# A change to a kernel

A Trainium2 kernel in raw Bass. Each change is traced through the code before it is run; then its result is given, and at the end why.

## The inputs

From the reference program:

~~~python
kernel_name = 'mk_adj_resnorm_d2_adj_r2_d7da6c'
~~~

The reference program's inputs, by name, type and shape:

~~~text
x: float32 [128, 64, 384]
adj: float32 [128, 64, 64]
L0_gnn_wq: float32 [384, 384]
L0_gnn_bq: float32 [384]
L0_gnn_wk: float32 [384, 384]
L0_gnn_bk: float32 [384]
L0_gnn_wv: float32 [384, 384]
L0_gnn_bv: float32 [384]
L0_gnn_wo: float32 [384, 384]
L0_gnn_bo: float32 [384]
L0_gnn_w1: float32 [384, 1536]
L0_gnn_b1: float32 [1536]
L0_gnn_w2: float32 [1536, 384]
L0_gnn_b2: float32 [384]
L0_gnn_alpha1: float32 [384]
L0_gnn_gamma1: float32 [384]
L0_gnn_alpha2: float32 [384]
L0_gnn_gamma2: float32 [384]
L1_gnn_Wq: float32 [384, 384]
L1_gnn_Wk: float32 [384, 384]
L1_gnn_Wv: float32 [384, 384]
L1_gnn_bv: float32 [384]
L1_gnn_Wo: float32 [384, 384]
L1_gnn_bo: float32 [384]
~~~

## The kernel

This version passes the check below. Parts that the changes do not touch are left out, as marked.

~~~python
from contextlib import ExitStack
import concourse.bass as bass
from concourse import mybir
F32 = mybir.dt.float32
F32R = mybir.dt.float32r
ALU = mybir.AluOpType
ACT = mybir.ActivationFunctionType
AX_X = mybir.AxisListType.X
P = 128
GRAPHS, NODES, D = 128, 64, 384
TOKENS = GRAPHS * NODES
TILES = 2
GROUP = TILES * P
GB = GROUP // NODES
NG = TOKENS // GROUP
KT = D // P
H0, H1 = 8, 12
DH0, DH1 = D // H0, D // H1
F = 1536
FC = F // P
FP = FC // 2
RING = 3
EPS_RMS, EPS_LN = 1e-6, 1e-5
ROOT = float(D) ** -0.5
SCALE0, SCALE1 = float(DH0) ** -0.5, float(D) ** -0.5
def head_blocks(heads):
    dh = D // heads
    blocks, span = [], []
    for t in range(KT):
        own = [h for h in range(heads) if h * dh < (t + 1) * P and (h + 1) * dh > t * P]
        span.append((len(blocks), len(blocks) + len(own), own[0]))
        blocks += [(t, h) for h in own]
    return blocks, span
BLOCKS0, SPAN0 = head_blocks(H0)
BLOCKS1, SPAN1 = head_blocks(H1)
NB0, NB1 = len(BLOCKS0), len(BLOCKS1)
def wait(eng, sem, value):
    if not isinstance(value, int) or value > 0:
        eng.wait_ge(sem, value)
def layer0(nc, block, sem, x, xT, adj, w, w_next, x2, shared):
    VW = DH0 + 1
    VE = H0 // 2 * VW
    with ExitStack() as ctx:
        def sb(name, shape, dt=F32):
            return ctx.enter_context(nc.sbuf_tensor(name, shape, dt))
        bank = [ctx.enter_context(nc.psum_tensor(f"a_bank{i}", [P, 512], F32)) for i in range(8)]
        A, B, ACC = bank[0:3], bank[3:6], bank[6:8]
        wide = {"wq": D, "wk": D, "wv": 2 * VE, "wo": D, "w1": F, "w2": D}
        tall = {n: FC if n == "w2" else KT for n in wide}
        W = {n: [sb(f"a_{n}_{s}", [P, tall[n], wide[n]], F32R) for s in ("hi", "lo")] for n in ("w1", "w2")}
        attn_W, ident = shared["W"], shared["ident"]
        for n in ("wq", "wk", "wv", "wo"):
            W[n] = [part[:, :, 0:wide[n]] for part in attn_W[n]]
        rows = {n: sb(f"a_{n}", [P, D]) for n in ("bo", "alpha1", "gamma1", "b2", "alpha2", "gamma2")}
        bv = sb("a_bv", [P, 2, H0 // 2, VW])
        mask = sb("a_mask", [P, NB0])
        kbias = sb("a_kbias", [P, NB0])
        bq, bk, b1 = sb("a_bq", [P, KT]), sb("a_bk", [P, KT]), sb("a_b1", [P, FC])
        half, eps_rms, eps_ln = (shared[n] for n in ("half", "eps_rms", "eps_ln"))
        sizes = [("xt_raw", KT * GROUP), ("x_bo", TILES * D), ("x_res", TILES * D),
                 ("q", KT * GROUP), ("k_blocks", GB * NB0 * NODES), ("v_nat", TILES * 2 * VE),
# ... lines 62 to 64 left out
        work = sb("a_work", [P, sum(n for _, n in sizes)])
# ... lines 66 to 69 left out
        STAGE_AT = sum(n for name, n in sizes[:[name for name, _ in sizes].index("q")])
# ... lines 71 to 90 left out
        zsum, nmean, nmean_c = (sb(f"a_{n}", [P, TILES]) for n in ("zsum", "nmean", "nmean_c"))
        bias_loaded, const_loaded, row_set = sem("bias_loaded"), sem("const_loaded"), sem("row_set")
        xt_loaded, x_loaded, res_loaded, adj_loaded, x2_stored = (
            sem(n) for n in ("xt_loaded", "x_loaded", "res_loaded", "adj_loaded", "x2_stored"))
        v_swapped = [sem(f"v_swapped{t}") for t in range(TILES)]
        stage_set, pairs_zeroed = sem("stage_set"), sem("pairs_zeroed")
        qk_mm, v_mm, s_mm, pt_mm, pv_mm, ct_mm, o_mm, x1t_mm, f1_mm, f2_mm = (
            sem(n) for n in ("qk_mm", "v_mm", "s_mm", "pt_mm", "pv_mm", "ct_mm", "o_mm", "x1t_mm", "f1_mm", "f2_mm"))
# ... lines 99 to 101 left out
        w_lo, kbias_set, xt_lo, k_done, x1t_lo, v_done, hid_lo, biased, maxed, shifted, rden_done, ctx_done = (
            sem(n) for n in ("w_lo", "kbias_set", "xt_lo", "k_done", "x1t_lo", "v_done", "hid_lo", "biased", "maxed",
                             "shifted", "rden_done", "ctx_done"))
# ... lines 105 to 111 left out
        SLOT = KT * 2 * shared["VE1"]
        first = [(n, w[n], attn_W[n], 0, KT, wide[n], i) for i, n in enumerate(("wq", "wk", "wv", "wo"))]
        SPARE_AT = sum(n for name, n in sizes[:[name for name, _ in sizes].index("x1")])
        spare = [work[:, SPARE_AT + i * 512:SPARE_AT + (i + 1) * 512] for i in range(6)]
        second = [("w1", w["w1"], t, c, 512) for t in range(KT) for c in range(0, F, 512)]
        second += [("w2", w["w2"], t, 0, D) for t in range(FC)]
        third = [(n, w_next[m], attn_W[n], 0, KT, 2 * shared["VE1"] if n == "wv" else D, i)
                 for i, (n, m) in enumerate(zip(("wq", "wk", "wv", "wo"), ("Wq", "Wk", "Wv", "Wo")))]
        first_loaded = [sem(f"first_loaded{i}") for i in range(4)]
        second_loaded = [sem(f"second_loaded{i}") for i in range(len(spare))]
        third_loaded = [sem(f"third_loaded{i}") for i in range(4)]
        second_hi, second_lo, second_end, third_hi, third_lo, third_set = (
            sem(n) for n in ("second_hi", "second_lo", "second_end", "third_hi", "third_lo", "third_set"))
        def stage(piece):
            return work[:, STAGE_AT + piece[6] * SLOT:STAGE_AT + piece[6] * SLOT + KT * piece[5]]
        def load_piece(sp, piece, loaded, dh):
            name, dram, _, t, k, cols, _ = piece
            src = dram.rearrange("(t p) c -> p t c", p=P)
            dst = stage(piece).rearrange("p (k c) -> p k c", k=KT)
            if name != "wv":
                sp.dma_start(dst, src).then_inc(loaded, 16)
                return
            dst = stage(piece).rearrange("p (k r h c) -> p k r h c", k=KT, r=2, c=dh + 1)
            src = src.rearrange("p k (h r d) -> p k r h d", r=2, d=dh)
            for kk in range(KT):
                for r in range(2):
                    sp.dma_start(dst[:, kk, r, :, 0:dh], src[:, kk, r]).then_inc(loaded, 16)
        def pieces_of(piece):
            return 16 * (2 * KT if piece[0] == "wv" else 1)
        def halves(piece, s):
            return piece[2][s][:, :, 0:piece[5]]
        def part(i, s):
            name, _, t, c, n = second[i]
            return W[name][s][:, t, c:c + n]
        SECOND = (range(0, 6), range(6, 9), range(9, 12), range(12, 15), range(15, len(second)))
        END = SECOND[-1][0]
        N_BIAS = 3 + 2
        N_CONST = 4 + len(rows) + 2
        last = {}
        @block.sync
        def _(sp):
            def load_xt(g):
                wait(sp, xt_lo, g)
                for k in range(KT):
                    sp.dma_start(xt_raw[:, k * GROUP:(k + 1) * GROUP], xT[k, g]).then_inc(xt_loaded, 16)
            def load_adj(g):
                wait(sp, biased, TILES * g)
                sp.dma_start(adj_in[:], adj[g]).then_inc(adj_loaded, 16)
            def load_x(g):
                wait(sp, y1_done, TILES * g)
                sp.dma_start(x_bo, x[g]).then_inc(x_loaded, 16)
            def load_res(g):
                wait(sp, z_done, TILES * g)
                sp.dma_start(x_res, x[g]).then_inc(res_loaded, 16)
            def swap_v(g, t):
                a, b = TILES * t, TILES * t + 1
                sp.wait_ge(v_done, TILES * g + t + 1)
                sp.dma_start(v_pairs[64:P, a, VE:2 * VE], v_nat[0:64, t, VE:2 * VE]).then_inc(v_swapped[t], 16)
                sp.dma_start(v_pairs[0:64, b, 0:VE], v_nat[64:P, t, 0:VE]).then_inc(v_swapped[t], 16)
            def store(g):
                sp.wait_ge(x2_done, TILES * (g + 1))
                sp.dma_start(x2[g], z).then_inc(x2_stored, 16)
            def load_row(dst, name):
                sp.dma_start(dst[:], w[name].rearrange("(a d) -> a d", a=1).broadcast_to([P, D])).then_inc(const_loaded, 16)
            def load_bv(row, name, dh, heads, loaded):
                src = w[name].rearrange("(a h r d) -> a r h d", a=1, r=2, d=dh)
                for r in range(2):
                    sp.dma_start(row[:, r, :, 0:dh], src[:, r].broadcast_to([P, heads // 2, dh])).then_inc(loaded, 16)
            load_xt(0)
            for i in range(2):
                load_piece(sp, first[i], first_loaded[i], DH0)
            for dst, name in ((bq, "bq"), (bk, "bk"), (mask, "mask0")):
                sp.dma_start(dst[:], w[name]).then_inc(bias_loaded, 16)
            sp.wait_ge(stage_set, 1)
            load_piece(sp, first[2], first_loaded[2], DH0)
            sp.wait_ge(row_set, 1)
            load_bv(bv, "bv", DH0, H0, bias_loaded)
            load_piece(sp, first[3], first_loaded[3], DH0)
            load_adj(0)
            for dst, name in ((ident, "ident"), (shared["mask"], "mask1"), (b1, "b1")):
                sp.dma_start(dst[:], w[name]).then_inc(const_loaded, 16)
            load_x(0)
            load_row(shared["bo"], "bo1")
            for name in rows:
                load_row(rows[name], name)
            load_bv(shared["bv"], "bv1", DH1, H1, const_loaded)
            def load_second(parts):
                for i in parts:
                    _, dram, t, c, n = second[i]
                    s = i % len(spare)
                    if i >= len(spare):
                        sp.wait_ge(second_lo, i - len(spare) + 1)
                    sp.dma_start(spare[s][:, 0:n], dram[t * P:(t + 1) * P, c:c + n]).then_inc(second_loaded[s], 16)
            def load_third():
                sp.wait_ge(third_set, 1)
                for i, piece in enumerate(third):
                    load_piece(sp, piece, third_loaded[i], DH1)
            def step(g, att=True, ffn=True, late=True, more=True):
                if att:
                    if more:
                        load_xt(g + 1)
                    if not ffn:
                        load_second(range(0, SECOND[2][0]))
                    for t in range(TILES):
                        swap_v(g, t)
                    if not ffn:
                        load_second(range(SECOND[2][0], len(second)))
                    if more:
                        load_adj(g + 1)
                elif ffn:
                    load_third()
                if late:
                    store(g - 2)
                if ffn:
                    load_res(g - 1)
                if att and more:
                    load_x(g + 1)
            step(0, ffn=False, late=False)
            step(1, late=False)
            with sp.Fori(2, NG - 1) as g:
                step(g)
            step(NG - 1, more=False)
            step(NG, att=False)
            last["sync"] = lambda: store(NG - 1)
        @block.tensor
        def _(pe):
            def mm3(out, lhs, rhs, first, last):
                for n, (a, b) in enumerate(((0, 0), (1, 0), (0, 1))):
                    r = pe.matmul(out, lhs[a], rhs[b], start=first and n == 0, stop=last and n == 2)
                return r
            def qk(g):
                wait(pe, xt_lo, g + 1)
                for u in range(3):
                    if isinstance(g, int) and g == 0:
                        pe.wait_ge(w_lo, 1 if u == 0 else 2)
                    if isinstance(g, int) and g == 1:
                        pe.wait_ge(*((q_done, u + 1) if u < 2 else (k_done, 1)))
                    elif not isinstance(g, int) or g > 1:
                        pe.wait_ge(silu_done, FP * (g - 1) - 2 + u)
                    for s in range(2):
                        m = 2 * u + s
                        n, m = ("wq", m) if m < KT else ("wk", m - KT)
                        for k in range(KT):
                            r = mm3(A[u][:, s * GROUP:(s + 1) * GROUP],
                                    [W[n][j][:, k, m * P:(m + 1) * P] for j in range(2)],
                                    [xt[j][:, k, :] for j in range(2)], k == 0, k == KT - 1)
                    r.then_inc(qk_mm, 1)
            def values(g, t, ffn):
                if isinstance(g, int) and g == 0:
                    pe.wait_ge(w_lo, 3)
                if t == 0:
                    wait(pe, ctxt_lo, TILES * g)
                elif ffn:
                    pe.wait_ge(x1t_lo, TILES * (g - 1) + 1)
                out = B[2 if t == 0 else 0]
                for k in range(KT):
                    r = mm3(out[:, 0:2 * VE], [xt[j][:, k, t * P:(t + 1) * P] for j in range(2)],
                            [W["wv"][j][:, k, :] for j in range(2)], k == 0, k == KT - 1)
                r.then_inc(v_mm, 1)
# ... lines 271 to 288 left out
            def turn_p(g, t):
                if isinstance(g, int) and g == 0:
                    pe.wait_ge(const_loaded, 16 * N_CONST)
                pe.wait_ge(exp_done, TILES * g + t + 1)
                if t == 0:
                    pe.wait_ge(v_done, TILES * g + 2)
                for h in range(H0 // 2):
                    r = pe.transpose(B[2 * t][:, h * P:(h + 1) * P], prob[:, t, h * P:(h + 1) * P], ident[:])
                r.then_inc(pt_mm, 1)
            def pv(g, t):
# ... lines 299 to 312 left out
            def turn_ctx(g, t):
                pe.wait_ge(ctx_done, TILES * g + t + 1)
                if t == 1:
                    pe.wait_ge(pt_done, TILES * g + 2)
                for k in range(KT):
                    r = pe.transpose(B[1 + t][:, k * P:(k + 1) * P], ctxt[:, t, k * P:(k + 1) * P], ident[:])
                r.then_inc(ct_mm, 1)
            def attn_out(g, t):
                if isinstance(g, int) and g == 0:
                    pe.wait_ge(w_lo, 4)
                pe.wait_ge(ctxt_lo, TILES * g + t + 1)
                if t == 0:
                    pe.wait_ge(ctx_done, TILES * g + 2)
                for k in range(KT):
                    r = mm3(B[t][:, 0:D], [ctx_t[j][:, t, k * P:(k + 1) * P] for j in range(2)],
                            [W["wo"][j][:, k, :] for j in range(2)], k == 0, k == KT - 1)
                r.then_inc(o_mm, 1)
            def turn_x1(f, t):
                pe.wait_ge(x1_done, TILES * f + t + 1)
                for k in range(KT):
                    r = pe.transpose(B[t][:, k * P:(k + 1) * P], x1[:, t, k * P:(k + 1) * P], ident[:])
                r.then_inc(x1t_mm, 1)
            def ffn1(f, p, att):
                if isinstance(f, int) and f == 0 and p == 0:
                    pe.wait_ge(second_lo, END)
                    pe.wait_ge(second_end, len(second) - END)
                if p == 0:
                    pe.wait_ge(x1t_lo, TILES * (f + 1))
# ... lines 341 to 351 left out
            def ffn2(f, p):
                pe.wait_ge(hid_lo, FP * f + p + 1)
                if p == 0:
                    wait(pe, y2_done, TILES * f)
                for s in range(2):
                    for t in range(TILES):
                        c = s * GROUP + t * P
                        r = mm3(ACC[t][:, 0:D], [hid[j][:, p % RING, c:c + P] for j in range(2)],
                                [W["w2"][j][:, 2 * p + s, :] for j in range(2)],
                                p == 0 and s == 0, p == FP - 1 and s == 1)
                r.then_inc(f2_mm, 1)
# ... lines 363 to 414 left out
        def _(act):
            def high(piece, loaded, done):
                act.wait_ge(loaded, pieces_of(piece))
                act.activation(halves(piece, 0), stage(piece).rearrange("p (k c) -> p k c", k=KT), ACT.Copy).then_inc(done, 1)
            def second_high(i):
                act.wait_ge(second_loaded[i % len(spare)], 16 * (i // len(spare) + 1))
                act.activation(part(i, 0), spare[i % len(spare)][:, 0:second[i][4]], ACT.Copy).then_inc(second_hi, 1)
            def split_x(g):
                act.wait_ge(xt_loaded, 16 * KT * (g + 1))
                wait(act, v_mm, TILES * g)
                act.activation(xt[0][:].rearrange("p k n -> p (k n)"), xt_raw, ACT.Copy).then_inc(xt_hi, 1)
            def take_q(g):
                wait(act, s_mm, TILES * g)
                act.wait_ge(qk_mm, 3 * g + 1)
                for m in range(2):
                    r = act.activation(q[:, m, :], A[0][:, m * GROUP:(m + 1) * GROUP], ACT.Identity, bias=bq[:, m:m + 1])
                r.then_inc(q_done, 1)
                act.wait_ge(qk_mm, 3 * g + 2)
                act.activation(q[:, 2, :], A[1][:, 0:GROUP], ACT.Identity, bias=bq[:, 2:3])
                for b in range(*SPAN0[0][:2]):
                    r = act.activation(k_blocks[:, :, b, :], A[1][:, GROUP:2 * GROUP].rearrange("p (g n) -> p g n", g=GB),
                                       ACT.Identity, bias=kbias[:, b:b + 1], scale=mask[:, b:b + 1])
                r.then_inc(q_done, 1)
            def keep_v(g, t):
                a, b = TILES * t, TILES * t + 1
                act.wait_ge(v_done, TILES * g + t + 1)
                act.activation(v_pairs[0:64, a, 0:VE], v_nat[0:64, t, 0:VE], ACT.Copy)
                act.activation(v_pairs[64:P, b, VE:2 * VE], v_nat[64:P, t, VE:2 * VE], ACT.Copy).then_inc(v_kept, 1)
            def x1t_high(f, t):
                act.wait_ge(x1t_mm, TILES * f + t + 1)
                wait(act, f1_mm, FP * f)
                act.activation(x1_t[0][:, :, t * P:(t + 1) * P], B[t][:, 0:D].rearrange("p (k n) -> p k n", k=KT),
                               ACT.Copy).then_inc(x1t_hi, 1)
            def hidden(f, p):
                act.wait_ge(f1_mm, FP * f + p + 1)
                wait(act, hid_lo, FP * f + p - 1)
                for s in range(2):
                    m = 2 * p + s
                    r = act.activation(silu[:, p % 2, s * GROUP:(s + 1) * GROUP], A[p % 3][:, s * GROUP:(s + 1) * GROUP],
                                       ACT.Silu, bias=b1[:, m:m + 1])
                r.then_inc(silu_done, 1)
                act.wait_ge(silu_done, FP * f + p + 1)
                wait(act, f2_mm, FP * f + p + 1 - RING)
                act.activation(hid[0][:, p % RING, :], silu[:, p % 2, :], ACT.Copy).then_inc(hid_hi, 1)
            def exp(g, t):
                act.wait_ge(shifted, TILES * g + t + 1)
                act.activation(prob[:, t, :], prob[:, t, :], ACT.Exp).then_inc(exp_done, 1)
            def take_pt(g, t):
                act.wait_ge(pt_mm, TILES * g + t + 1)
                wait(act, pv_mm, TILES * (g - 1) + t + 1)
                act.activation(pt[:, t, :], B[2 * t][:, :], ACT.Copy).then_inc(pt_done, 1)
            def ctxt_high(g, t):
                act.wait_ge(ct_mm, TILES * g + t + 1)
                wait(act, o_mm, TILES * (g - 1) + t + 1)
                act.activation(ctx_t[0][:, t, :], B[1 + t][:, 0:D], ACT.Copy).then_inc(ctxt_hi, 1)
            def square(src, done, out, result, n, t, junk, bias=0.0):
                act.wait_ge(done, n)
                act.activation(junk, src[:, t, :], ACT.Square, bias=bias, scale=ROOT, accum_out=out[:, t:t + 1]).then_inc(result, 1)
            def mean_square(f):
                for t in range(TILES):
                    square(z, y2_done, ssq2, sq2_done, TILES * f + t + 1, t, silu[:, t, 0:D])
            def variance(e):
                for t in range(TILES):
                    square(z, mean_done, ssq3, sq3_done, 2 * (e + 1), t, ctxt[:, t, :], bias=nmean_c[:, t:t + 1])
            high(first[0], first_loaded[0], w_hi)
            split_x(0)
            for i in range(1, 4):
                high(first[i], first_loaded[i], w_hi)
            act.wait_ge(bias_loaded, 16 * N_BIAS)
            act.wait_ge(kbias_set, 1)
            def step(g, att=True, ffn=True, late=True, more=True):
                f, e = g - 1, g - 2
                fresh = att and not ffn
                if att:
                    take_q(g)
                if ffn:
                    for t in range(TILES):
                        x1t_high(f, t)
                if late:
                    variance(e)
                if ffn:
                    hidden(f, 0)
                if fresh:
                    for i in SECOND[0]:
                        second_high(i)
                    act.wait_ge(pairs_zeroed, 1)
                if att:
                    for t in range(TILES):
                        keep_v(g, t)
                if ffn:
                    hidden(f, 1)
                if fresh:
                    split_x(g + 1)
                    for i in SECOND[1]:
                        second_high(i)
                if att:
                    for t in range(TILES):
                        exp(g, t)
                if fresh:
                    for i in SECOND[2]:
                        second_high(i)
                if ffn:
                    hidden(f, 2)
                if att:
                    for t in range(TILES):
                        take_pt(g, t)
                if ffn:
                    for p in (3, 4):
                        if not att:
                            high(third[p - 3], third_loaded[p - 3], third_hi)
                        hidden(f, p)
                if fresh:
                    for i in SECOND[3]:
                        second_high(i)
                elif att and more:
                    split_x(g + 1)
                if att:
                    for t in range(TILES):
                        ctxt_high(g, t)
                elif ffn:
                    high(third[2], third_loaded[2], third_hi)
                if ffn:
                    hidden(f, 5)
                if fresh:
                    for i in SECOND[4]:
                        second_high(i)
                    act.wait_ge(const_loaded, 16 * N_CONST)
                if att:
                    for t in range(TILES):
                        square(x1, y1_done, ssq1, sq1_done, TILES * g + t + 1, t, ctxt[:, t, :])
                elif ffn:
                    high(third[3], third_loaded[3], third_hi)
                if ffn and att:
                    mean_square(f)
            step(0, ffn=False, late=False)
            step(1, late=False)
            with act.Fori(2, NG - 1) as g:
                step(g)
            step(NG - 1, more=False)
            step(NG, att=False)
            last["scalar"] = (lambda: mean_square(NG - 1), lambda: variance(NG - 1))
        @block.vector
        def _(dve):
            dve.memset(bv[:], 1.0)
            dve.memset(shared["bv"][:], 1.0).then_inc(row_set, 1)
            dve.memset(stage(first[2]), 0.0).then_inc(stage_set, 1)
            def low(piece, hi, count, done):
                dve.wait_ge(hi, count)
                dve.tensor_tensor(halves(piece, 1), stage(piece).rearrange("p (k c) -> p k c", k=KT),
                                  halves(piece, 0).bitcast(F32), ALU.subtract).then_inc(done, 1)
            def split_second(i):
                dve.wait_ge(second_hi, i + 1)
                dve.tensor_tensor(part(i, 1), spare[i % len(spare)][:, 0:second[i][4]], part(i, 0).bitcast(F32),
                                  ALU.subtract).then_inc(second_end, 1)
            def split_x(g):
                dve.wait_ge(xt_hi, g + 1)
                dve.tensor_tensor(xt[1][:].rearrange("p k n -> p (k n)"), xt_raw,
                                  xt[0][:].bitcast(F32).rearrange("p k n -> p (k n)"), ALU.subtract).then_inc(xt_lo, 1)
            def take_k(g):
                dve.wait_ge(qk_mm, 3 * g + 3)
                wait(dve, s_mm, TILES * g)
                for k in (1, 2):
                    for b in range(*SPAN0[k][:2]):
                        r = dve.tensor_scalar(k_blocks[:, :, b, :],
                                              A[2][:, (k - 1) * GROUP:k * GROUP].rearrange("p (g n) -> p g n", g=GB),
                                              bk[:, k:k + 1], mask[:, b:b + 1], ALU.add, ALU.mult)
                r.then_inc(k_done, 1)
            def x1t_low(f, t):
                dve.wait_ge(x1t_hi, TILES * f + t + 1)
                hi, lo = (x1_t[j][:, :, t * P:(t + 1) * P] for j in range(2))
                dve.tensor_tensor(lo, B[t][:, 0:D].rearrange("p (k n) -> p k n", k=KT), hi.bitcast(F32),
                                  ALU.subtract).then_inc(x1t_lo, 1)
            def take_v(g, t):
                dve.wait_ge(v_mm, TILES * g + t + 1)
                wait(dve, v_swapped[t], 32 * g)
                wait(dve, v_kept, TILES * (g - 1) + t + 1)
                wait(dve, pv_mm, TILES * (g - 1) + t + 1)
                dve.tensor_tensor(v_nat[:, t, :], B[2 if t == 0 else 0][:, 0:2 * VE],
                                  bv[:].rearrange("p r h c -> p (r h c)"), ALU.add).then_inc(v_done, 1)
            def hidden_low(f, p):
                dve.wait_ge(hid_hi, FP * f + p + 1)
                dve.tensor_tensor(hid[1][:, p % RING, :], silu[:, p % 2, :], hid[0][:, p % RING, :].bitcast(F32),
                                  ALU.subtract).then_inc(hid_lo, 1)
# ... lines 598 to 611 left out
            def take_ctx(g, t):
                o = B[1 - t][:, 0:2 * VE].rearrange("p (h c) -> p h c", c=VW)
                dve.wait_ge(pv_mm, TILES * g + t + 1)
                dve.reciprocal(rden[:, t, :], o[:, :, DH0]).then_inc(rden_done, 1)
                dve.wait_ge(rden_done, TILES * g + t + 1)
                wait(dve, ct_mm, TILES * (g - 1) + t + 1)
                dve.tensor_tensor(ctxt[:, t, :].rearrange("p (h c) -> p h c", h=H0), o[:, :, 0:DH0],
                                  rden[:, t, :].unsqueeze(2).broadcast_to([P, H0, DH0]), ALU.mult).then_inc(ctx_done, 1)
            def ctxt_low(g, t):
                dve.wait_ge(ctxt_hi, TILES * g + t + 1)
                dve.tensor_tensor(ctx_t[1][:, t, :], B[1 + t][:, 0:D], ctx_t[0][:, t, :].bitcast(F32),
                                  ALU.subtract).then_inc(ctxt_lo, 1)
            def take_y1(g, t):
                dve.wait_ge(o_mm, TILES * g + t + 1)
                if t == 0:
                    dve.wait_ge(xbo_done, g + 1)
                wait(dve, x1t_mm, TILES * (g - 1) + t + 1)
                wait(dve, x1b2_done, TILES * (g - 1) + t + 1)
                dve.tensor_tensor(x1[:, t, :], B[t][:, 0:D], x_bo[:, t, :], ALU.add).then_inc(y1_done, 1)
            def scale_x1(g, t):
                dve.wait_ge(rstd1_done, g + 1)
                dve.scalar_tensor_tensor(out=x1[:, t, :], in0=x1[:, t, :], scalar=rstd1[:, t:t + 1], in1=rows["alpha1"][:],
                                         op0=ALU.mult, op1=ALU.mult).then_inc(x1_scaled, 1)
            def take_y2(f, t):
                dve.wait_ge(f2_mm, FP * (f + 1))
                dve.wait_ge(x1b2_done, TILES * f + t + 1)
                if t == 0:
                    wait(dve, x2_stored, 16 * f)
                dve.tensor_tensor(z[:, t, :], ACC[t][:, 0:D], x1_b2[:, t, :], ALU.add).then_inc(y2_done, 1)
            def rms_norm(e):
                dve.wait_ge(rstd2_done, e + 1)
                for t in range(TILES):
                    dve.scalar_tensor_tensor(out=z[:, t, :], in0=z[:, t, :], scalar=rstd2[:, t:t + 1],
                                             in1=rows["alpha2"][:], op0=ALU.mult, op1=ALU.mult).then_inc(z_scaled, 1)
                dve.wait_ge(xres_done, e + 1)
                for t in range(TILES):
# ... lines 648 to 653 left out
            def layer_norm(e):
                dve.wait_ge(rstd3_done, e + 1)
                for t in range(TILES):
                    dve.tensor_scalar(z[:, t, :], z[:, t, :], nmean[:, t:t + 1], rstd3[:, t:t + 1],
                                      ALU.add, ALU.mult).then_inc(x2_done, 1)
            low(first[0], w_hi, 1, w_lo)
            split_x(0)
            for i in range(1, 4):
                low(first[i], w_hi, i + 1, w_lo)
            dve.wait_ge(bias_loaded, 16 * N_BIAS)
            dve.wait_ge(w_lo, len(first))
            for k in range(KT):
                b0, b1_, _h = SPAN0[k]
                r = dve.tensor_scalar(kbias[:, b0:b1_], mask[:, b0:b1_], bk[:, k:k + 1], None, ALU.mult)
            r.then_inc(kbias_set, 1)
            def step(g, att=True, ffn=True, late=True, more=True):
# ... lines 670 to 686 left out
                if fresh:
                    split_x(g + 1)
                if att:
                    for t in range(TILES):
# ... lines 691 to 704 left out
                if att and more and not fresh:
                    split_x(g + 1)
                if att:
                    for t in range(TILES):
# ... lines 709 to 713 left out
                if fresh:
                    for i in SECOND[-1]:
                        split_second(i)
                    dve.wait_ge(second_lo, END)
                    dve.wait_ge(second_end, len(second) - END)
                    dve.wait_ge(const_loaded, 16 * N_CONST)
                if att:
                    for t in range(TILES):
# ... lines 722 to 739 left out
        def _(pool):
# ... lines 741 to 743 left out
            pool.wait_ge(half_set, 3)
            pool.wait_ge(w_lo, len(first))
            pool.memset(v["v_pairs"], 0.0).then_inc(pairs_zeroed, 1)
            def split_second(i):
                pool.wait_ge(second_hi, i + 1)
                pool.tensor_tensor(part(i, 1), spare[i % len(spare)][:, 0:second[i][4]], part(i, 0).bitcast(F32),
                                   ALU.subtract).then_inc(second_lo, 1)
            def add_row(tensor, row, t):
                return pool.tensor_tensor(tensor[:, t, :], tensor[:, t, :], rows[row][:], ALU.add)
            def bias_x(g):
                pool.wait_ge(x_loaded, 16 * (g + 1))
                for t in range(TILES):
                    r = add_row(x_bo, "bo", t)
                r.then_inc(xbo_done, 1)
            def bias_res(e):
                pool.wait_ge(res_loaded, 16 * (e + 1))
                for t in range(TILES):
                    r = add_row(x_res, "gamma2", t)
                r.then_inc(xres_done, 1)
            def root(g, mean_sq, ready, ms, ms_done, eps, out, done):
                pool.wait_ge(ready, TILES * (g + 1))
                pool.tensor_tensor(ms[:], mean_sq[:], eps[:], ALU.add).then_inc(ms_done, 1)
                pool.wait_ge(ms_done, g + 1)
                pool.tensor_tensor(out[:], ms[:], half[:], ALU.pow).then_inc(done, 1)
            def step(g, att=True, ffn=True, late=True, more=True):
# ... lines 769 to 773 left out
                if att and not ffn:
                    for i in range(SECOND[2][0]):
                        split_second(i)
                    pool.wait_ge(const_loaded, 16 * N_CONST)
                if att:
                    bias_x(g)
                if att and not ffn:
                    for i in range(SECOND[2][0], END):
                        split_second(i)
                if att:
# ... lines 784 to 789 left out
                if att:
                    for t in range(TILES):
                        pool.wait_ge(x1_done, TILES * g + t + 1)
                        wait(pool, y2_done, TILES * (g - 1) + t + 1)
                        pool.tensor_tensor(x1_b2[:, t, :], x1[:, t, :], rows["b2"][:], ALU.add).then_inc(x1b2_done, 1)
            step(0, ffn=False, late=False)
            step(1, late=False)
# ... lines 797 to 801 left out
    return last, {"f1_mm": (f1_mm, FP * NG), "silu_done": (silu_done, FP * NG), "y2_done": (y2_done, TILES * NG),
                  "third_lo": (third_lo, len(third)), "x2_stored": x2_stored}
def layer1(nc, block, sem, x2, adj, out, shared, last, free):
    VW = DH1 + 1
    VE = H1 // 2 * VW
    S = H1 * NODES
    with ExitStack() as ctx:
        def sb(name, shape, dt=F32):
            return ctx.enter_context(nc.sbuf_tensor(name, shape, dt))
        one = [ctx.enter_context(nc.psum_tensor(f"b_bank{i}", [P, 512], F32)) for i in range(4)]
        two = [ctx.enter_context(nc.psum_tensor(f"b_banks{i}", [P, 1024], F32)) for i in range(2)]
        W = {n: shared["W"][n.lower()] for n in ("Wq", "Wk", "Wv", "Wo")}
        ident, mask, bo = shared["ident"], shared["mask"], shared["bo"]
        half, eps_ln, bv = shared["half"], shared["eps_ln"], shared["bv"]
        x_in, res, y = sb("b_x", [P, TILES, D]), sb("b_res", [P, TILES, D]), sb("b_y", [P, TILES, D])
        adj_in, bias = sb("b_adj", [P, TILES, NODES]), sb("b_bias", [P, TILES, NODES])
# ... lines 818 to 824 left out
        ctx_t = [sb(f"b_ctxt_{s}", [P, TILES, D], F32R) for s in ("hi", "lo")]
        smax, samax, rden = (sb(f"b_{n}", [P, TILES, H1]) for n in ("smax", "samax", "rden"))
        ysum, nmean, nmean_c, ssq = (sb(f"b_{n}", [P, TILES]) for n in ("ysum", "nmean", "nmean_c", "ssq"))
        var, rstd = sb("b_var", [P, TILES]), sb("b_rstd", [P, TILES])
        pairs_zeroed = sem("b_pairs_zeroed")
        x_loaded, res_loaded, adj_loaded, out_stored = (sem("b_" + n) for n in (
            "x_loaded", "res_loaded", "adj_loaded", "out_stored"))
# ... lines 832 to 836 left out
        xt_lo, k_done, v_done, biased, maxed, magnitude, rden_done, rden_masked, ctx_done, ctxt_lo = (
            sem("b_" + n) for n in ("xt_lo", "k_done", "v_done", "biased", "maxed", "magnitude", "rden_done",
                                    "rden_masked", "ctx_done", "ctxt_lo"))
# ... lines 840 to 843 left out
        def _(sp):
            def load_x(g):
                wait(sp, xt_mm, TILES * g)
                sp.dma_start(x_in[:], x2[g]).then_inc(x_loaded, 16)
            def load_res(g):
                wait(sp, y_done, TILES * g)
                sp.dma_start(res[:], x2[g]).then_inc(res_loaded, 16)
            def load_adj(g):
                wait(sp, bias_done, g)
                sp.dma_start(adj_in[:], adj[g]).then_inc(adj_loaded, 16)
            def swap_v(g, t):
                a, b = TILES * t, TILES * t + 1
                sp.wait_ge(v_done, TILES * g + t + 1)
                sp.dma_start(v_pairs[64:P, a, VE:2 * VE], v_nat[0:64, t, VE:2 * VE]).then_inc(v_swapped[t], 16)
                sp.dma_start(v_pairs[0:64, b, 0:VE], v_nat[64:P, t, 0:VE]).then_inc(v_swapped[t], 16)
            def store(g):
                sp.wait_ge(out_done, TILES * (g + 1))
                sp.dma_start(out[g], y[:]).then_inc(out_stored, 16)
            sp.wait_ge(*free["f1_mm"])
            sp.wait_ge(free["x2_stored"], 16 * (NG - 1))
            load_x(0)
            load_adj(0)
            def step(g, front=True, back=True, late=True, more=True):
                if front and more:
                    load_x(g + 1)
                if front and not back:
                    last["sync"]()
# ... lines 871 to 889 left out
        def _(pe):
            def mm3(out, lhs, rhs, first, last):
                for n, (a, b) in enumerate(((0, 0), (1, 0), (0, 1))):
                    r = pe.matmul(out, lhs[a], rhs[b], start=first and n == 0, stop=last and n == 2)
                return r
            def turn_x(g, t):
                pe.wait_ge(x_loaded, 16 * (g + 1))
                wait(pe, q_done, 2 * g)
                wait(pe, k_done, g)
                for k in range(KT):
                    r = pe.transpose(one[1 + t][:, k * P:(k + 1) * P], x_in[:, t, k * P:(k + 1) * P], ident[:])
                r.then_inc(xt_mm, 1)
            def qk(g):
                pe.wait_ge(xt_lo, TILES * (g + 1))
                wait(pe, ctxt_lo, TILES * (g - 1))
                for u in range(3):
                    for s in range(2):
                        m = 2 * u + s
                        n, m = ("Wq", m) if m < KT else ("Wk", m - KT)
                        for k in range(KT):
                            r = mm3(one[u][:, s * GROUP:(s + 1) * GROUP],
                                    [W[n][j][:, k, m * P:(m + 1) * P] for j in range(2)],
                                    [xt[j][:, k, :] for j in range(2)], k == 0, k == KT - 1)
                    r.then_inc(qk_mm, 1)
            def values(g, t):
                if t == 0:
                    wait(pe, y_done, TILES * (g - 1))
                else:
                    pe.wait_ge(q_done, 2 * g + 1)
                out = one[3 if t == 0 else 0]
                for k in range(KT):
                    r = mm3(out[:, 0:2 * VE], [xt[j][:, k, t * P:(t + 1) * P] for j in range(2)],
                            [W["Wv"][j][:, k, :] for j in range(2)], k == 0, k == KT - 1)
                r.then_inc(v_mm, 1)
# ... lines 924 to 937 left out
            def turn_p(g, t):
                pe.wait_ge(exp_done, TILES * g + t + 1)
                if t == 0:
                    wait(pe, y_done, TILES * g)
                for h in range(H1 // 2):
                    r = pe.transpose(two[t][:, h * P:(h + 1) * P], prob[:, t, h * P:(h + 1) * P], ident[:])
                r.then_inc(pt_mm, 1)
# ... lines 945 to 958 left out
            def turn_ctx(g, t, front):
                pe.wait_ge(ctx_done, TILES * g + t + 1)
                if front:
                    pe.wait_ge(v_done, TILES * (g + 1) + t + 1)
                for k in range(KT):
                    r = pe.transpose(one[3 if t == 0 else 0][:, k * P:(k + 1) * P], ctxt[:, t, k * P:(k + 1) * P], ident[:])
                r.then_inc(ct_mm, 1)
            def attn_out(g, t, front):
                pe.wait_ge(ctxt_lo, TILES * g + t + 1)
                if t == 1 and front:
                    pe.wait_ge(biased, TILES * (g + 1) + 1)
                o = one[3] if t == 0 else two[0]
                for k in range(KT):
                    r = mm3(o[:, 0:D], [ctx_t[j][:, t, k * P:(k + 1) * P] for j in range(2)],
                            [W["Wo"][j][:, k, :] for j in range(2)], k == 0, k == KT - 1)
                r.then_inc(o_mm, 1)
# ... lines 975 to 1015 left out
        def _(act):
            def xt_high(g, t):
                act.wait_ge(xt_mm, TILES * g + t + 1)
                wait(act, v_mm, TILES * g)
                act.activation(xt[0][:, :, t * P:(t + 1) * P], one[1 + t][:, 0:D].rearrange("p (k n) -> p k n", k=KT),
                               ACT.Copy).then_inc(xt_hi, 1)
            def take_q(g):
                wait(act, s_mm, TILES * g)
                act.wait_ge(qk_mm, 3 * g + 1)
                act.activation(q[:, 0:2, :].rearrange("p k n -> p (k n)"), one[0][:], ACT.Copy).then_inc(q_done, 1)
                act.wait_ge(qk_mm, 3 * g + 2)
                act.activation(q[:, 2, :], one[1][:, 0:GROUP], ACT.Copy)
                for b in range(*SPAN1[0][:2]):
                    r = act.activation(k_blocks[:, :, b, :], one[1][:, GROUP:2 * GROUP].rearrange("p (g n) -> p g n", g=GB),
                                       ACT.Copy, scale=mask[:, b:b + 1])
                r.then_inc(q_done, 1)
            def keep_v(g, t):
                a, b = TILES * t, TILES * t + 1
                act.wait_ge(v_done, TILES * g + t + 1)
                act.activation(v_pairs[0:64, a, 0:VE], v_nat[0:64, t, 0:VE], ACT.Copy)
                act.activation(v_pairs[64:P, b, VE:2 * VE], v_nat[64:P, t, VE:2 * VE], ACT.Copy).then_inc(v_kept, 1)
            def exp(g, t):
                act.wait_ge(shifted, TILES * g + t + 1)
                act.activation(prob[:, t, :], prob[:, t, :], ACT.Exp).then_inc(exp_done, 1)
            def take_pt(g, t):
                act.wait_ge(pt_mm, TILES * g + t + 1)
                wait(act, pv_mm, TILES * (g - 1) + t + 1)
                act.activation(pt[:, t, :], two[t][:, 0:S], ACT.Copy).then_inc(pt_done, 1)
            def ctxt_high(g, t):
                act.wait_ge(ct_mm, TILES * g + t + 1)
                wait(act, o_mm, TILES * (g - 1) + t + 1)
                act.activation(ctx_t[0][:, t, :], one[3 if t == 0 else 0][:, 0:D], ACT.Copy).then_inc(ctxt_hi, 1)
            def square(g, t):
                act.wait_ge(mean_done, 2 * (g + 1))
                act.activation(ctxt[:, t, :], y[:, t, :], ACT.Square, bias=nmean_c[:, t:t + 1], scale=ROOT,
                               accum_out=ssq[:, t:t + 1]).then_inc(sq_done, 1)
            for t in range(TILES):
                xt_high(0, t)
            last["scalar"][0]()
            act.wait_ge(pairs_zeroed, 1)
            def step(g, front=True, back=True, more=True):
                b = g - 1
# ... lines 1058 to 1087 left out
        def _(dve):
            def xt_low(g, t):
                dve.wait_ge(xt_hi, TILES * g + t + 1)
                hi, lo = (xt[j][:, :, t * P:(t + 1) * P] for j in range(2))
                dve.tensor_tensor(lo, one[1 + t][:, 0:D].rearrange("p (k n) -> p k n", k=KT), hi.bitcast(F32),
                                  ALU.subtract).then_inc(xt_lo, 1)
            def take_k(g):
                dve.wait_ge(qk_mm, 3 * g + 3)
                wait(dve, s_mm, TILES * g)
                for k in (1, 2):
                    for b in range(*SPAN1[k][:2]):
                        r = dve.tensor_scalar(k_blocks[:, :, b, :],
                                              one[2][:, (k - 1) * GROUP:k * GROUP].rearrange("p (g n) -> p g n", g=GB),
                                              mask[:, b:b + 1], None, ALU.mult)
                r.then_inc(k_done, 1)
            def take_v(g, t):
                dve.wait_ge(v_mm, TILES * g + t + 1)
                wait(dve, v_swapped[t], 32 * g)
                wait(dve, v_kept, TILES * (g - 1) + t + 1)
                wait(dve, pv_mm, TILES * (g - 1) + t + 1)
                dve.tensor_tensor(v_nat[:, t, :], one[3 if t == 0 else 0][:, 0:2 * VE],
                                  bv[:].rearrange("p r h c -> p (r h c)"), ALU.add).then_inc(v_done, 1)
            def soften(g, t):
                s = score[:, t, :].rearrange("p (h n) -> p h n", h=H1)
# ... lines 1112 to 1122 left out
            def take_ctx(g, t):
                o = one[1 + t][:, 0:2 * VE].rearrange("p (h c) -> p h c", c=VW)
                dve.wait_ge(pv_mm, TILES * g + t + 1)
                dve.reciprocal(rden[:, t, :], o[:, :, DH1]).then_inc(rden_done, 1)
                dve.wait_ge(rden_done, TILES * g + t + 1)
                dve.wait_ge(magnitude, TILES * g + t + 1)
                dve.scalar_tensor_tensor(out=rden[:, t, :], in0=samax[:, t, :], scalar=0.0, in1=rden[:, t, :],
                                         op0=ALU.is_gt, op1=ALU.mult).then_inc(rden_masked, 1)
                dve.wait_ge(rden_masked, TILES * g + t + 1)
                wait(dve, ct_mm, TILES * (g - 1) + t + 1)
                dve.tensor_tensor(ctxt[:, t, :].rearrange("p (h c) -> p h c", h=H1), o[:, :, 0:DH1],
                                  rden[:, t, :].unsqueeze(2).broadcast_to([P, H1, DH1]), ALU.mult).then_inc(ctx_done, 1)
            def ctxt_low(g, t):
                dve.wait_ge(ctxt_hi, TILES * g + t + 1)
                dve.tensor_tensor(ctx_t[1][:, t, :], one[3 if t == 0 else 0][:, 0:D], ctx_t[0][:, t, :].bitcast(F32),
                                  ALU.subtract).then_inc(ctxt_lo, 1)
            def finish(g):
                dve.wait_ge(res_done, g + 1)
                wait(dve, out_stored, 16 * g)
                for t in range(TILES):
                    dve.wait_ge(o_mm, TILES * g + t + 1)
                    o = one[3] if t == 0 else two[0]
                    dve.scalar_tensor_tensor(out=y[:, t, :], in0=o[:, 0:D], scalar=1.0, in1=res[:, t, :], op0=ALU.mult,
                                             op1=ALU.add, accum_out=ysum[:, t:t + 1]).then_inc(y_done, 1)
                dve.wait_ge(y_done, TILES * (g + 1))
                dve.tensor_scalar(nmean[:], ysum[:], -1.0 / D, None, ALU.mult).then_inc(mean_done, 1)
                dve.tensor_scalar(nmean_c[:], ysum[:], -ROOT / D, None, ALU.mult).then_inc(mean_done, 1)
            def norm(g):
                dve.wait_ge(rstd_done, g + 1)
                for t in range(TILES):
                    dve.tensor_scalar(y[:, t, :], y[:, t, :], nmean[:, t:t + 1], rstd[:, t:t + 1],
                                      ALU.add, ALU.mult).then_inc(out_done, 1)
            for t in range(TILES):
                xt_low(0, t)
            last["vector"][0]()
            dve.memset(v_pairs[:], 0.0).then_inc(pairs_zeroed, 1)
            def step(g, front=True, back=True, late=True, more=True):
                b = g - 1
# ... lines 1161 to 1194 left out
            def double_adj(g):
                pool.wait_ge(adj_loaded, 16 * (g + 1))
                wait(pool, biased, TILES * g)
                pool.tensor_tensor(bias[:], adj_in[:], adj_in[:], ALU.add).then_inc(bias_done, 1)
            def bias_res(g):
                pool.wait_ge(res_loaded, 16 * (g + 1))
                for t in range(TILES):
                    r = pool.tensor_tensor(res[:, t, :], res[:, t, :], bo[:], ALU.add)
                r.then_inc(res_done, 1)
            def shift(g, t):
                s, p = (b[:, t, :].rearrange("p (h n) -> p h n", h=H1) for b in (score, prob))
                pool.wait_ge(maxed, TILES * g + t + 1)
                wait(pool, pt_mm, TILES * (g - 1) + t + 1)
                pool.tensor_tensor(p, s, smax[:, t, :].unsqueeze(2).broadcast_to([P, H1, NODES]),
                                   ALU.subtract).then_inc(shifted, 1)
            def root(g):
                pool.wait_ge(sq_done, TILES * (g + 1))
                pool.tensor_tensor(var[:], ssq[:], eps_ln[:], ALU.add).then_inc(var_done, 1)
                pool.wait_ge(var_done, g + 1)
                pool.tensor_tensor(rstd[:], var[:], half[:], ALU.pow).then_inc(rstd_done, 1)
            def step(g, front=True, back=True, more=True):
                if front and not back:
                    last["gpsimd"]()
                if front:
                    double_adj(g)
                if back:
                    bias_res(g - 1)
                if front:
                    for t in range(TILES):
                        shift(g, t)
                if back:
                    root(g - 1)
# ... lines 1227 to 1232 left out
def program(nc, a, out):
    x2 = nc.dram_tensor("x2", (TOKENS, D), F32).ap()
    def groups(ap):
        return ap.rearrange("(g t p) d -> g p t d", t=TILES, p=P)
# ... lines 1237 to 1243 left out
    with ExitStack() as ctx:
        def sb(name, shape, dt=F32):
            return ctx.enter_context(nc.sbuf_tensor(name, shape, dt))
        def sem(name):
            return ctx.enter_context(nc.semaphore(name))
        shared = {"W": {n: [sb(f"{n}_{s}", [P, KT, 2 * VE1 if n == "wv" else D], F32R) for s in ("hi", "lo")]
                        for n in ("wq", "wk", "wv", "wo")},
                  "ident": sb("ident", [P, P]), "mask": sb("mask_l1", [P, NB1]), "bo": sb("bo_l1", [P, D]),
                  "bv": sb("bv_l1", [P, 2, H1 // 2, DH1 + 1]), "VE1": VE1}
# ... lines 1253 to 1256 left out
def kernel(**inputs):
# ... lines 1258 to 1260 left out
    def block_mask(heads, blocks):
        rows = np.arange(P)[:, None]
        tile = np.array([t for t, _ in blocks])[None, :]
        head = np.array([h for _, h in blocks])[None, :]
        return ((rows + P * tile) // (D // heads) == head).astype(np.float32)
# ... lines 1266 to 1281 left out
    for name, value in host.items():
        arrays[f"in_{name}"] = value
        args[name] = nc.dram_tensor(f"in_{name}", value.shape, F32, kind="ExternalInput").ap()
    out = nc.dram_tensor("out", (TOKENS, D), F32, kind="ExternalOutput").ap()
# ... lines 1286 to 1289 left out
~~~

## The check

Each version is built for the chip and then run in the instruction-level simulator with its race detector on. The run must end, and the outputs must be finite and agree with the reference within bounds. A version can fail by a data race, a semaphore race, a deadlock, NaN or inf, wrong values, a read of memory that it has not written, or a refusal by the build. The simulator fills memory that was never written with NaN and refuses most reads of bytes that still belong to an earlier tile. The race detector takes semaphore waits and drains, with what follows from them, as order. Queue order serves between TensorE's matmuls and transposes, except in the row-tile case below; on another engine it does not order a compute instruction's write after an earlier compute instruction's read, whatever the distance. It also counts as data races, when nothing orders them, two engines on one PSUM bank and 32-partition quadrant, reads included; two matmuls from different row tiles of one tiling mode into one bank and quadrant; and two Pool instructions in which different Q7 cores both read or both write the same 16 partitions, the cores being counted from each operand's start partition. A wait on an engine's compute instruction covers its earlier compute instructions. Most reads of SBUF or PSUM bytes last written under another tensor's name are refused, padding included.

## Change 1, to the kernel above

~~~diff
--- before.py
+++ after.py
@@ -177,6 +177,14 @@
                 src = w[name].rearrange("(a h r d) -> a r h d", a=1, r=2, d=dh)
                 for r in range(2):
                     sp.dma_start(row[:, r, :, 0:dh], src[:, r].broadcast_to([P, heads // 2, dh])).then_inc(loaded, 16)
+            def load_consts():
+                for dst, name in ((ident, "ident"), (shared["mask"], "mask1"), (b1, "b1")):
+                    sp.dma_start(dst[:], w[name]).then_inc(const_loaded, 16)
+                load_x(0)
+                load_row(shared["bo"], "bo1")
+                for name in rows:
+                    load_row(rows[name], name)
+                load_bv(shared["bv"], "bv1", DH1, H1, const_loaded)
             load_xt(0)
             for i in range(2):
                 load_piece(sp, first[i], first_loaded[i], DH0)
@@ -188,13 +196,6 @@
             load_bv(bv, "bv", DH0, H0, bias_loaded)
             load_piece(sp, first[3], first_loaded[3], DH0)
             load_adj(0)
-            for dst, name in ((ident, "ident"), (shared["mask"], "mask1"), (b1, "b1")):
-                sp.dma_start(dst[:], w[name]).then_inc(const_loaded, 16)
-            load_x(0)
-            load_row(shared["bo"], "bo1")
-            for name in rows:
-                load_row(rows[name], name)
-            load_bv(shared["bv"], "bv1", DH1, H1, const_loaded)
             def load_second(parts):
                 for i in parts:
                     _, dram, t, c, n = second[i]
@@ -211,11 +212,12 @@
                     if more:
                         load_xt(g + 1)
                     if not ffn:
-                        load_second(range(0, SECOND[2][0]))
+                        load_second(SECOND[0])
+                        load_consts()
                     for t in range(TILES):
                         swap_v(g, t)
                     if not ffn:
-                        load_second(range(SECOND[2][0], len(second)))
+                        load_second(range(SECOND[1][0], len(second)))
                     if more:
                         load_adj(g + 1)
                 elif ffn:
@@ -495,23 +497,21 @@
                 if ffn:
                     hidden(f, 0)
                 if fresh:
+                    split_x(g + 1)
+                    act.wait_ge(pairs_zeroed, 1)
+                if att:
+                    for t in range(TILES):
+                        keep_v(g, t)
+                if ffn:
+                    hidden(f, 1)
+                if fresh:
                     for i in SECOND[0]:
                         second_high(i)
-                    act.wait_ge(pairs_zeroed, 1)
-                if att:
-                    for t in range(TILES):
-                        keep_v(g, t)
-                if ffn:
-                    hidden(f, 1)
-                if fresh:
-                    split_x(g + 1)
-                    for i in SECOND[1]:
-                        second_high(i)
                 if att:
                     for t in range(TILES):
                         exp(g, t)
                 if fresh:
-                    for i in SECOND[2]:
+                    for i in (*SECOND[1], *SECOND[2]):
                         second_high(i)
                 if ffn:
                     hidden(f, 2)
~~~

### Trace

1. The hunks in order.
 - Hunk 1 adds `load_consts()` on the sync queue: `ident`, `shared["mask"]`, `b1`, `load_x(0)`, `bo1`, six rows and `bv1`, on `const_loaded` and `x_loaded`.
 - Hunk 2 removes the same DMAs from the sync prologue.
 - Hunk 3, sync `step(0)`: before the two `swap_v` calls the queue now has `load_second(SECOND[0])` and `load_consts()`, in place of `load_second(range(0, 9))`. Pieces 6 to 20 follow the swaps. It touches the six `spare` slots, `second_loaded`, `second_lo` and `v_pairs`.
 - Hunk 4, scalar `step(0)`: `split_x(1)` moves before the `pairs_zeroed` wait and `keep_v`. Pieces 0..5 go after `keep_v`, and pieces 6..11 go after `exp`.

2. Constants count. `N_CONST` is 4 + 6 + 2 = 12. `load_consts` gives 3 + 1 + 6 + 2 = 12 increments of 16, so 192. Every printed wait is `const_loaded, 16 * N_CONST`, the full total. `shared["bv"]` was set by the vector memset, and sync passed `sp.wait_ge(row_set, 1)` earlier on the same queue. `load_x(0)` has a wait value of 0 and is skipped. No wait inside `load_consts` can block, and each printed first reader waits on 192 or on `x_loaded` 16. This closes.

3. Does moving the constants stall anyone? Tensor `turn_p(0,0)` needs 192. Sync issues those DMAs before `swap_v(0,0)`, and within `step(0)` after only the wait in `load_xt(1)`, which is `xt_lo` 1. The vector queue supplies that in its prologue `split_x(0)`. No cycle arises here.

4. Scalar `split_x(1)` earlier. It waits `xt_loaded` 16*3*2 = 96 and `v_mm` 2. `load_xt(1)` is first in sync `step(0)`. `v_mm` 2 comes from `values(0,0)` and `values(0,1)`, which wait on `w_lo` 3 but on no scalar action that now follows `split_x(1)`. The old `keep_v(0,1)` needed `v_done` 2, hence `v_mm` 2, at a neighbouring place. The overwrite of `xt[0]` remains after the tensor reads through `v_mm`, and after the vector read through `xt_lo` 1 to `load_xt(1)` to `xt_loaded`. This closes.

5. Do pieces 6..11 after `exp(0,t)` form a cycle? Pool runs `split_second(0..8)` and needs `second_hi` 9, which now comes after `exp` waits `shifted` 2. Should Pool produce `shifted` later in its step, that would deadlock. The printed Pool helpers of layer 0 are `split_second`, `add_row`, `bias_x`, `bias_res` and `root`, none of them a shift. `shifted` is declared in the group with `k_done`, `v_done`, `biased` and `maxed`, names that belong mostly to the vector queue. The softmax lines and parts of both steps are left out, so this reading is likely but not proved.

6. Slot reuse: piece 6 waits `second_lo` 1, piece 9 waits 4, piece 12 waits 7 and piece 20 waits 15. Pool supplies 15 in all (`END` = 15). Piece 6 loads after Pool finished piece 0, and Pool's read follows the scalar read through `second_hi`. Each slot semaphore therefore has one load in flight. On scalar, pieces 0..5 now need no later sync load, and 6..8 need `second_lo` 1..3, which Pool gives once pieces 0..2 are high. There is no cycle.

7. The waits that left the front of `swap_v`. Before the change, sync ran `load_second(range(0, 9))`, and pieces 6, 7 and 8 executed `sp.wait_ge(second_lo, i - len(spare) + 1)` with values 1, 2 and 3 before the swaps. `second_lo` is incremented by Pool's `split_second`. On the Pool queue that stands after `pool.memset(v["v_pairs"], 0.0).then_inc(pairs_zeroed, 1)`. A wait on an engine's compute instruction covers its earlier compute instructions, so the memset was complete before the swaps. In the new order, `SECOND[0]` is `range(0, 6)`, for which `if i >= len(spare)` is false every time. `load_consts` has no positive wait either. So the old ordering is gone.

8. Does another chain put the memset before the swap? `swap_v(0,0)` waits only `v_done` 1, then writes `v_pairs[64:P, 0, VE:2 * VE]` and `v_pairs[0:64, 1, 0:VE]`. `v_done` 1 comes from `take_v(0,0)`, which waits `v_mm` 1; its `v_swapped`, `v_kept` and `pv_mm` values are not positive. `v_mm` 1 comes from `values(0,0)`, which waits `w_lo` 3, with `ctxt_lo` value 0 skipped. The `w_lo` chain goes back through `w_hi` and the first loads. None of these includes a Pool instruction after the memset.

9. From the other end, the memset waits `half_set` 3 and `w_lo` 4. It clears all of `v_pairs`, including the swapped halves, and nothing printed makes it wait for, or be waited on by, sync. The printed waits on `pairs_zeroed` are scalar's `act.wait_ge(pairs_zeroed, 1)`, before `keep_v` only. Scalar work after that wait is not in the chain to `v_done`: `take_q(0)` and `split_x(1)` come before it.

10. Could vector's omitted lines before `take_v` carry such a wait? Lines 670 to 686 are left out, and the diff does not alter them. `keep_v`'s explicit wait, placed right after a wait on `v_done`-independent work, suggests that `v_done` does not imply zeroing. A hidden wait is possible but nothing printed hints at it.

11. Effect of the missing edge: Pool's write and a DMA write to the same SBUF bytes are unordered. In real time the memset starts at `w_lo` 4, while `v_done` needs the value matmuls as well, so zeros may usually land first and the values may be right. The race detector counts semaphore waits and drains, with what follows from them, as order, so timing does not rescue it. The later tensor reads wait elsewhere and come after this write pair.

12. Weighing. The one firm fault is the write-write pair on `v_pairs` between Pool's memset and the first group's `swap_v` DMAs, met early in `step(0)`. It would be reported whichever lands first. The `shifted` question of step 5 is weaker, since the semaphore groups point to the vector queue. Constants, slot reuse and the `xt` reuse hold. The forecast is a data race.

Verdict before the run: it fails with a data race (chance of passing: 6 in 100).

### Result

The version failed with a data race.

~~~text
RaceCondition: Single-core race (core 0)
WRITE(a_work) without proper synchronization with prior op WRITE(a_work) which is Pool instruction #8, but this WRITE is only synchronized with Pool instructions through #4. The current op is SDMA packets on HWDGE queue of SP (qSPDynamicHW) engines 0,1,2,3,4,5,6,7,8,9,10,11,12,13,14,15 (#40 on engine 0).
Prior Instruction I-2677 :  PL Memset wait:S[w_lo]>=4 out=[dt.float32@a_work_set+6416:[[14128, 128], [1, 1568]]] mode=Const constant=0  update:S[pairs_zeroed]++1
Current Instruction I-96 :  SP DMACopy wait:S[v_done]>=1 out=[dt.float32@a_work_set+910804:[[14128, 64], [1, 196]]] in=[dt.float32@a_work_set+5828:[[14128, 64], [1, 196]]] queue=qSPDynamicHW mode=Copy oob_is_err=True cce_op=AluOpType.bypass single_packet=False ant_dge_precooked=False  update:S[v_swapped0]+=16
~~~

## Trying a fix

Steps 7 to 9 found it: Pool #8 is the `v_pairs` memset raising `pairs_zeroed`; I-96 is `swap_v(0,0)`, behind `v_done` 1 only and so synchronized through Pool #4. Sync needs `pairs_zeroed` 1 before the swaps; one wait after `load_consts()` supplies it and keeps the new load order.

~~~diff
--- before.py
+++ after.py
@@ -215,4 +215,5 @@
                         load_second(SECOND[0])
                         load_consts()
+                        sp.wait_ge(pairs_zeroed, 1)
                     for t in range(TILES):
                         swap_v(g, t)
~~~

Every swap now follows the memset. The wait cannot close a cycle through printed lines: Pool needs `w_lo` 4, fed by prologue loads that sync issued earlier, and `half_set` 3, whose source is likely early too. Scalar takes `exp` before pieces 9 to 11 in both orders, and only `bias_x` stands between Pool's two groups of splits, so a later `shifted` is unlikely to deadlock. The left-out lines carry the remaining risk. Chance of passing: 90 in 100.

The patched version passed the check.

The run confirms that the one wait cures the fault, though on no chip was it run. It gives up only a swap's freedom to start before the memset, and both moves stay. The forecast's "only `bias_x` stands between" is false: `pool.wait_ge(const_loaded, 16 * N_CONST)` stands there too. Its words on `half_set` and `shifted` guessed at left-out lines. Layer 1 needs no mending: its memset precedes `take_v` on the vector queue.

## Why change 1 failed

The check's rule decides: outside TensorE's matmuls and transposes, two writes to the same bytes need an order made by semaphore waits or drains, with what follows from them, and likely timing is none. Before the change, the slot-reuse waits of pieces 6 to 8 supplied it by the way.

A chip is exposed too. The Trainium skill (The Big Picture) says unsynchronised access to the same memory is a real hazard. A late memset would put zeros over swapped values. How often that happens on a chip was not measured.

The trace in hindsight. Steps 7 and 8 decided it, naming the lost `second_lo` waits and a `v_done` chain without the memset.

Step 9 is false where it says nothing printed makes the memset "be waited on by, sync": sync's `second_lo` 1 wait for piece 6 covers it, but only after the swaps. Its "wait for" is false too: the memset's `w_lo` 4 wait depends, through `w_hi` and `first_loaded`, on sync's weight loads, though not on the swaps.

Step 5 guessed from the declaration of `shifted`, since the softmax and step lines are left out; step 4 leaned on the left-out tensor step, and step 11's last sentence on the left-out lines of `pv`. The patched version, which keeps both moves, shows no deadlock there in the simulator. Step 10's doubt about a hidden wait is settled by "only synchronized with Pool instructions through #4".

To carry over. When instructions are moved past others on one queue, list the waits that move with them. Check whether such a wait, here one for slot reuse, also ordered another engine's access, here a one-time memset, before an access that now runs ahead of the wait. If it did, and no other chain gives that order, put a wait for it in place.
